# A change to a kernel

A Trainium2 kernel in Tile. Each change is traced through the code before it is run; then its result is given, and at the end why.

## The inputs

From the reference program:

~~~python
kernel_name = 'mk_sandwich_d1_jaxref_r8_67650f'
_drawn_inputs = setup_inputs
def setup_inputs(seed: int=0):
    np.random.seed(seed)
    _w = jnp.asarray
    def _L0_attn_setup():
        import jax, jax.numpy as jnp
        import numpy as np
        B, T, C = (4, 512, 256)
        key = jax.random.key(seed)
        k0, k1, k2, k3 = jax.random.split(key, 4)
        s = 0.02
        x = jax.random.normal(k0, (B, T, C), jnp.float32)
        W_act = jax.random.normal(k1, (C, 2 * C), jnp.float32) * s
        W_val = jax.random.normal(k2, (C, C), jnp.float32) * s
        W_rec = jax.random.normal(k3, (C, 2 * C), jnp.float32) * s
        return {'x': x, 'W_act': W_act, 'W_val': W_val, 'W_rec': W_rec}
    _L0_attn_in = _L0_attn_setup()
    def _L0_ffn_setup():
        import jax, jax.numpy as jnp
        import numpy as np
        B, S, H = (2, 64, 256)
        E, I, K = (64, 176, 6)
        NS = 2
        SH_I = I * NS
        key = jax.random.key(seed)
        ks = jax.random.split(key, 6)
        s = 0.02
        return {'hidden_states': jax.random.normal(ks[0], (B, S, H), jnp.float32), 'gate_w': jax.random.normal(ks[1], (E, H), jnp.float32) * s, 'experts_w1': jax.random.normal(ks[2], (E, I, H), jnp.float32) * s, 'experts_w2': jax.random.normal(ks[3], (E, H, I), jnp.float32) * s, 'shared_gate_up': jax.random.normal(ks[4], (2 * SH_I, H), jnp.float32) * s, 'shared_down': jax.random.normal(ks[5], (H, SH_I), jnp.float32) * s}
    _L0_ffn_in = _L0_ffn_setup()
    _d = {'L0_attn_x': _L0_attn_in['x'], 'L0_attn_W_act': _L0_attn_in['W_act'], 'L0_attn_W_val': _L0_attn_in['W_val'], 'L0_attn_W_rec': _L0_attn_in['W_rec'], 'L0_ffn_gate_w': _L0_ffn_in['gate_w'], 'L0_ffn_experts_w1': _L0_ffn_in['experts_w1'], 'L0_ffn_experts_w2': _L0_ffn_in['experts_w2'], 'L0_ffn_shared_gate_up': _L0_ffn_in['shared_gate_up'], 'L0_ffn_shared_down': _L0_ffn_in['shared_down']}
    _x0 = _d['L0_attn_x']
    _d['L0_attn_x'] = jax.random.normal(jax.random.fold_in(jax.random.key(seed), 1), (2, 512, 256), dtype=_x0.dtype)
    del _x0
    return _d
def setup_inputs(seed=0):
    import zlib
    import numpy as np
    out = dict(_drawn_inputs(seed))
    spreads = {}
    factors = {}
    for name, (base, spread) in spreads.items():
        noise = np.random.default_rng([zlib.crc32(name.encode()), seed]).standard_normal(out[name].shape)
        drawn = base * np.exp(spread * noise) if base else spread * noise
        out[name] = jnp.asarray(drawn.astype(out[name].dtype))
    for name, factor in factors.items():
        out[name] = (out[name] * factor).astype(out[name].dtype)
    return out
~~~

## The kernel

This version passes the check below.

~~~python
from contextlib import ExitStack
import concourse.bass as bass
import concourse.tile as tile
from concourse import mybir
from concourse.bass import ts
from concourse.masks import make_identity
from concourse._compat import with_exitstack
F32 = mybir.dt.float32
BF16 = mybir.dt.bfloat16
I32 = mybir.dt.int32
U32 = mybir.dt.uint32
AF = mybir.ActivationFunctionType
ALU = mybir.AluOpType
AX = mybir.AxisListType
P = 128
B, T, C = 2, 512, 256
NT = B * T
NTT = NT // P
TPB = T // P
KC = C // P
E, I, TOPK = 64, 176, 6
IB = I - P
SH = 352
EPS = 1e-5
SH_CHUNKS = [(0, 128), (128, 128), (256, 96)]
CAP = NT
NOV = NT * TOPK // P
FLOAT = 1
G = 2
NG = E // G
DEST = C + E
ROW = DEST + E
WROW = 2 * I + C
SEL = 131072.0
MAGIC = 12582912.0
NEG = -3.0e38
GONE = -3.3e38
FAR = 1048576.0
ORDERED = {mybir.EngineType.PE, mybir.EngineType.DVE, mybir.EngineType.Activation, mybir.EngineType.SP}
SYNC = mybir.DependencyInfo(mybir.DependencyClass.Sync, mybir.DependencyReason.DATA)
@with_exitstack
def block_kernel(ctx: ExitStack, tc, x, w_act, w_rec, w_val, gate, wa, wb, wb_one, sh_gu, sh_dn, out):
    nc = tc.nc
    const = ctx.enter_context(tc.tile_pool(name="const", bufs=1))
    data = ctx.enter_context(tc.tile_pool(name="data", bufs=1))
    stat = ctx.enter_context(tc.tile_pool(name="stat", bufs=4))
    FIRST, SECOND = 7, 3
    wpool = ctx.enter_context(tc.tile_pool(name="wpool", bufs=FIRST))
    dram = ctx.enter_context(tc.tile_pool(name="dram", bufs=1, space=bass.MemoryType.DRAM))
    ps = ctx.enter_context(tc.tile_pool(name="ps", bufs=7, space=bass.MemoryType.PSUM))
    mix_stack = ExitStack()
    work = mix_stack.enter_context(tc.tile_pool(name="work", bufs=2))
    mix = mix_stack.enter_context(tc.tile_pool(name="mix", bufs=1))
    x_sb = data.tile([P, NTT, C], F32, name="x_sb")
    for b in range(B):
        nc.sync.dma_start(x_sb[:, ts(b, TPB), :], x[b].rearrange("(i p) c -> p i c", p=P))
    w_act_sb = mix.tile([P, 4, C], F32, name="w_act_sb")
    nc.sync.dma_start(w_act_sb, w_act.rearrange("(k p) c -> p k c", p=P))
    w_rec_sb = mix.tile([P, 4, C], F32, name="w_rec_sb")
    nc.sync.dma_start(w_rec_sb, w_rec.rearrange("(k p) c -> p k c", p=P))
    w_val_sb = mix.tile([P, 2, C], F32, name="w_val_sb")
    nc.sync.dma_start(w_val_sb, w_val.rearrange("r p c -> p r c"))
    gate_sb = const.tile([P, KC, E], F32, name="gate_sb")
    nc.sync.dma_start(gate_sb, gate.rearrange("(k p) e -> p k e", p=P))
    sh_gu_sb = const.tile([P, KC, 2 * SH], F32, name="sh_gu_sb")
    nc.sync.dma_start(sh_gu_sb, sh_gu.rearrange("(k p) j -> p k j", p=P))
    sh_dn_sb = const.tile([P, len(SH_CHUNKS), C], F32, name="sh_dn_sb")
    for j, (o, n) in enumerate(SH_CHUNKS):
        nc.sync.dma_start(sh_dn_sb[:n, j, :], sh_dn[o : o + n, :])
    weights = {}
    def load_weights(g, pool):
        wa_sb = pool.tile([P, G, WROW], F32, tag="wa", name="wa_sb")
        nc.sync.dma_start(wa_sb, wa[g * G : (g + 1) * G].rearrange("g p r -> p g r"))
        wb_sb = pool.tile([G * IB, G, C], F32, tag="wb", name="wb_sb")
        nc.sync.dma_start(wb_sb, wb[g])
        weights[g] = (wa_sb, wb_sb)
    ident = const.tile([P, P], F32, name="ident")
    make_identity(nc, ident)
    eps_sb = const.tile([P, 1], F32, name="eps_sb")
    nc.gpsimd.memset(eps_sb, EPS)
    upper = const.tile([P, P], BF16, name="upper")
    nc.gpsimd.memset(upper, 1.0)
    nc.gpsimd.affine_select(
        out=upper, in_=upper, compare_op=ALU.is_ge, fill=0.0, base=0, pattern=[[1, P]],
        channel_multiplier=-1,
    )
    ones = const.tile([P, P], BF16, name="ones")
    nc.gpsimd.memset(ones, 1.0)
    big = const.tile([P, P], BF16, name="big")
    nc.gpsimd.memset(big, 0.0)
    nc.gpsimd.affine_select(
        out=big, in_=big, compare_op=ALU.not_equal, fill=SEL, base=0, pattern=[[-1, P]],
        channel_multiplier=1,
    )
    iota_i = const.tile([P, P], I32, name="iota_i")
    nc.gpsimd.iota(iota_i, pattern=[[1, P]], base=0, channel_multiplier=0)
    iota_f = const.tile([P, P], F32, name="iota_f")
    nc.gpsimd.tensor_copy(iota_f, iota_i)
    part_i = const.tile([P, 1], I32, name="part_i")
    nc.gpsimd.iota(part_i, pattern=[[0, 1]], base=0, channel_multiplier=1)
    part_f = const.tile([P, 1], F32, name="part_f")
    nc.gpsimd.tensor_copy(part_f, part_i)
    where = const.tile([P, NTT, 2], BF16, name="where")
    nc.gpsimd.tensor_scalar(where[:, :, 0], iota_f[:, :NTT], 1.0, None, ALU.add)
    nc.gpsimd.tensor_copy(where[:, :, 1], part_f.to_broadcast([P, NTT]))
    ecap = const.tile([P, TPB, E], BF16, name="ecap")
    nc.gpsimd.memset(ecap, 0.0)
    for i in range(TPB):
        nc.gpsimd.tensor_scalar(ecap[0:1, i, :], iota_f[0:1, :E], float(CAP), None, ALU.mult)
    blank = const.tile([P, ROW], F32, name="blank")
    nc.gpsimd.memset(blank[:, :DEST], 0.0)
    nc.gpsimd.iota(blank[:, DEST:].bitcast(I32), pattern=[[0, E]], base=int(FAR), channel_multiplier=0)
    xs_d = dram.tile([E * CAP, ROW], F32, name="xs_d")
    xs_v = xs_d.rearrange("(e r) c -> r e c", e=E)
    for e in range(0, E, 16):
        nc.sync.dma_start(xs_v[:P, e : e + 16, :], blank.unsqueeze(1).to_broadcast([P, 16, ROW]))
    tok_d = dram.tile([NT, ROW], F32, name="tok_d")
    tok_v = tok_d.rearrange("(i p) c -> p i c", p=P)
    for g in range(FIRST):
        load_weights(g, wpool)
    tok = data.tile([P, NTT, ROW], F32, name="tok")
    first_i = const.tile([P, NTT], I32, name="first_i")
    for i in range(NTT):
        nc.gpsimd.iota(
            first_i[:, i : i + 1],
            pattern=[[0, 1]],
            base=TOPK * (i * P - i % TPB) - 1,
            channel_multiplier=TOPK,
        )
    first_f = const.tile([P, NTT], F32, name="first_f")
    nc.gpsimd.tensor_copy(first_f, first_i)
    y_d = dram.tile([NT * TOPK, C], F32, name="y_d")
    y_sh = data.tile([P, NTT, C], F32, name="y_sh")
    def layernorm(dst, src, n):
        mv = stat.tile([P, TPB, 2], F32, tag="mv", name="mv")
        for i in range(n):
            st = stat.tile([P, 6], F32, tag="st", name="st")
            nc.vector.bn_stats(st, src[:, i, :])
            nc.vector.bn_aggr(mv[:, i, :], st)
        sd = stat.tile([P, TPB], F32, tag="sd", name="sd")
        nc.scalar.activation(sd[:, :n], mv[:, :n, 1], AF.Sqrt, bias=eps_sb)
        rstd = stat.tile([P, TPB], F32, tag="rstd", name="rstd")
        nc.vector.reciprocal(rstd[:, :n], sd[:, :n])
        for i in range(n):
            nc.vector.tensor_scalar(
                dst[:, i, :], src[:, i, :], mv[:, i, 0:1], rstd[:, i : i + 1], ALU.subtract, ALU.mult
            )
    def to_channel_major(dst_of, src):
        for k in range(KC):
            pt = ps.tile([P, T], F32, tag="ps", name="pt")
            for i in range(TPB):
                nc.tensor.transpose(pt[:, ts(i, P)], src[:, i, ts(k, P)], ident)
            nc.vector.tensor_copy(dst_of(k), pt)
    xnT = mix.tile([P, KC, B, T + 1], F32, name="xnT")
    nc.gpsimd.memset(xnT[:, :, :, 0:1], 0.0)
    for b in range(B):
        xn = work.tile([P, TPB, C], F32, tag="tok", name="xn", bufs=2)
        layernorm(xn, x_sb[:, ts(b, TPB), :], TPB)
        to_channel_major(lambda k: xnT[:, k, b, 1 : T + 1], xn)
    z = mix.tile([P, 2, B, T], F32, name="z")
    for b in range(B):
        for ri in range(2):
            pz = ps.tile([P, T], F32, tag="ps", name="pz")
            for kk in range(4):
                o = kk // KC
                nc.tensor.matmul(
                    pz,
                    w_act_sb[:, kk, ts(ri, P)],
                    xnT[:, kk % KC, b, o : o + T],
                    start=(kk == 0),
                    stop=(kk == 3),
                )
            nc.vector.tensor_scalar_max(z[:, ri, b, :], pz, 0.0)
        nc.scalar.activation(z[:, :, b, :], z[:, :, b, :], AF.Sigmoid)
    r4 = mix.tile([P, NTT, C], F32, name="r4")
    for i in range(0, NTT, 2):
        pr = ps.tile([P, 2, C], F32, tag="ps", name="pr")
        for j in range(2):
            b, t0 = (i + j) // TPB, ((i + j) % TPB) * P
            for kk in range(4):
                o = t0 + kk // KC
                nc.tensor.matmul(
                    pr[:, j, :],
                    xnT[:, kk % KC, b, o : o + P],
                    w_rec_sb[:, kk, :],
                    start=(kk == 0),
                    stop=(kk == 3),
                )
        rr = r4[:, i : i + 2, :]
        nc.vector.tensor_scalar_max(rr, pr, 0.0)
        nc.scalar.activation(rr, rr, AF.Sigmoid)
        nc.scalar.activation(rr, rr, AF.Square)
        nc.scalar.activation(rr, rr, AF.Square)
    t1 = mix.tile([P, NT], F32, name="t1")
    mm = mix.tile([P, NT], F32, name="mm")
    cm = mix.tile([P, NT], F32, name="cm")
    rm = mix.tile([P, NT], F32, name="rm")
    zf = z.rearrange("p r b t -> p r (b t)")
    for b in range(B):
        s = ts(b, T)
        nc.vector.tensor_mul(mm[:, s], zf[:, 0, s], zf[:, 0, s])
        nc.gpsimd.tensor_mul(t1[:, s], zf[:, 1, s], zf[:, 1, s])
        nc.vector.tensor_add(mm[:, s], mm[:, s], t1[:, s])
        nc.vector.tensor_tensor_scan(cm[:, s], mm[:, s], mm[:, s], 0.0, ALU.max, ALU.max)
        nc.scalar.activation(mm[:, s], cm[:, s], AF.Sqrt)
        nc.vector.reciprocal(rm[:, s], mm[:, s])
        nc.vector.tensor_mul(mm[:, s], rm[:, s], rm[:, s])
        nc.vector.tensor_mul(mm[:, s], mm[:, s], cm[:, s])
        nc.vector.tensor_scalar(mm[:, s], mm[:, s], -0.5, 1.5, ALU.mult, ALU.add)
        nc.vector.tensor_mul(rm[:, s], rm[:, s], mm[:, s])
        for ri in range(2):
            nc.vector.tensor_mul(zf[:, ri, s], zf[:, ri, s], rm[:, s])
    for d in range(T.bit_length() - 1):
        h = 1 << d
        n = NT // (2 * h)
        zb = zf.rearrange("p r (n w h) -> p r n w h", w=2, h=h)
        up = zb[:, :, :, 1, :]
        m1 = mix.tile([P, 2, n, h], F32, tag="m1", name="m1", bufs=2)
        m2 = mix.tile([P, 2, n, h], F32, tag="m2", name="m2", bufs=2)
        for ri, m in ((0, m1), (1, m2)):
            last = zb[:, ri, :, 0, h - 1 : h]
            for rj in range(2):
                nc.vector.tensor_mul(m[:, rj], up[:, rj], last.to_broadcast([P, n, h]))
        nc.vector.tensor_sub(up[:, 0], m1[:, 0], m2[:, 1])
        nc.vector.tensor_add(up[:, 1], m1[:, 1], m2[:, 0])
    x1 = data.tile([P, NTT, C], F32, name="x1")
    x2T = data.tile([P, KC, NT], F32, name="x2T")
    hsh = data.tile([P, len(SH_CHUNKS), NT], F32, name="hsh")
    sel = data.tile([P, NTT, E], BF16, name="sel")
    lg = data.tile([P, NTT, E + 10], F32, name="lg")
    nc.gpsimd.memset(lg[:, :, E : E + 2], NEG)
    rank = data.tile([P, NTT, E], F32, name="rank")
    slot_i = data.tile([P, NTT, TOPK], I32, name="slot_i")
    cnt = ps.tile([P, E], F32, tag="cnt", name="cnt", bufs=1)
    scatters = []
    def shared_up(j, b):
        o, n = SH_CHUNKS[j]
        pg = ps.tile([P, T], F32, tag="ps", name="pg")
        pu = ps.tile([P, T], F32, tag="ps", name="pu")
        for pp, off in ((pg, o), (pu, SH + o)):
            for k in range(KC):
                nc.tensor.matmul(
                    pp[:n, :],
                    sh_gu_sb[:, k, off : off + n],
                    x2T[:, k, ts(b, T)],
                    start=(k == 0),
                    stop=(k == KC - 1),
                )
        hT = hsh[:, j, ts(b, T)]
        nc.scalar.activation(hT[:n, :], pg[:n, :], AF.Silu)
        nc.vector.tensor_mul(hT[:n, :], hT[:n, :], pu[:n, :])
    def shared_down(b):
        for i in range(0, TPB, 2):
            psh = ps.tile([P, 2, C], F32, tag="ps", name="psh")
            for u in range(2):
                for j, (o, n) in enumerate(SH_CHUNKS):
                    nc.tensor.matmul(
                        psh[:, u, :],
                        hsh[:n, j, ts(b * TPB + i + u, P)],
                        sh_dn_sb[:n, j, :],
                        start=(j == 0),
                        stop=(j == len(SH_CHUNKS) - 1),
                    )
            nc.scalar.copy(y_sh[:, b * TPB + i : b * TPB + i + 2, :], psh)
    for b in range(B):
        bt = ts(b, TPB)
        y = work.tile([P, TPB, C], F32, tag="tok", name="y", bufs=2)
        for i in range(0, TPB, 2):
            pv = ps.tile([P, 2, C], F32, tag="ps", name="pv")
            for j in range(2):
                for ri in range(2):
                    nc.tensor.matmul(
                        pv[:, j, :],
                        z[:, ri, b, ts(i + j, P)],
                        w_val_sb[:, ri, :],
                        start=(ri == 0),
                        stop=(ri == 1),
                    )
            nc.vector.tensor_mul(y[:, i : i + 2, :], pv, r4[:, b * TPB + i : b * TPB + i + 2, :])
        x1b = x1[:, bt, :]
        layernorm(y, y, TPB)
        nc.vector.tensor_add(x1b, x_sb[:, bt, :], y)
        x2 = tok[:, bt, :C]
        layernorm(x2, x1b, TPB)
        to_channel_major(lambda k: x2T[:, k, ts(b, T)], x2)
        pl = ps.tile([P, TPB, E], F32, tag="ps", name="pl")
        for i in range(TPB):
            for k in range(KC):
                nc.tensor.matmul(
                    pl[:, i, :],
                    x2T[:, k, ts(b * TPB + i, P)],
                    gate_sb[:, k, :],
                    start=(k == 0),
                    stop=(k == KC - 1),
                )
        lb = lg[:, bt, :]
        nc.vector.tensor_copy(lb[:, :, :E], pl)
        for i in range(TPB):
            nc.vector.max(lb[:, i, E + 2 :], lb[:, i, :E])
        nc.vector.memset(lb[:, :, E + 8 :], NEG)
        rest = work.tile([P, TPB, E + 2], F32, tag="rest", name="rest", bufs=2)
        for i in range(TPB):
            nc.vector.match_replace(rest[:, i, :], lb[:, i, E + 2 :], lb[:, i, : E + 2], GONE)
        selb = sel[:, bt, :]
        nc.vector.tensor_scalar(selb, rest[:, :, :E], (NEG + GONE) / 2, None, ALU.is_lt)
        ex = work.tile([P, TPB, E + 8], F32, tag="ex", name="ex", bufs=2)
        nc.vector.tensor_tensor(
            ex, lb[:, :, : E + 8], lb[:, :, E + 2 : E + 3].to_broadcast([P, TPB, E + 8]), ALU.subtract
        )
        nc.scalar.activation(ex, ex, AF.Exp)
        code = ps.tile([P, TPB, E], F32, tag="ps", name="code")
        nc.tensor.matmul(code, upper, selb, start=True, stop=False)
        for j in range(b * TPB):
            nc.tensor.matmul(
                code, ones, sel[:, j : j + 1, :].to_broadcast([P, TPB, E]), start=False, stop=False
            )
        for j in range(TPB - 1):
            nc.tensor.matmul(
                code[:, j + 1 :, :],
                ones,
                sel[:, b * TPB + j : b * TPB + j + 1, :].to_broadcast([P, TPB - 1 - j, E]),
                start=False,
                stop=False,
            )
        nc.tensor.matmul(code, ones, ecap, start=False, stop=False)
        nc.tensor.matmul(code, big, selb, start=False, stop=True)
        for j in range(TPB):
            first, last = b == 0 and j == 0, b == B - 1 and j == TPB - 1
            nc.tensor.matmul(cnt, ones, sel[:, b * TPB + j, :], start=first, stop=last)
        nc.scalar.copy(rank[:, bt, :], code)
        slot = stat.tile([P, TPB, 8], F32, tag="slot", name="slot", bufs=2)
        for i in range(TPB):
            nc.vector.max(slot[:, i, :], code[:, i, :])
        nc.vector.tensor_scalar(slot_i[:, bt, :], slot[:, :, :TOPK], -(SEL + 1.0), None, ALU.add)
        tsum = stat.tile([P, TPB], F32, tag="tsum", name="tsum")
        nc.vector.tensor_reduce(tsum, ex[:, :, E + 2 :], AX.X, ALU.add)
        nc.vector.reciprocal(tsum, tsum)
        upto = work.tile([P, TPB, E], F32, tag="upto", name="upto", bufs=2)
        flat = selb.rearrange("p i e -> p (i e)")
        nc.vector.tensor_tensor_scan(upto.rearrange("p i e -> p (i e)"), flat, flat, 0.0, ALU.add, ALU.max)
        nc.vector.tensor_add(
            tok[:, bt, DEST:].bitcast(I32), upto, first_f[:, bt].unsqueeze(2).to_broadcast([P, TPB, E])
        )
        nc.vector.tensor_mul(tok[:, bt, C:DEST], ex[:, :, :E], tsum.unsqueeze(2).to_broadcast([P, TPB, E]))
        nc.sync.dma_start(tok_v[:, bt, :], tok[:, bt, :])
        for i in range(b * TPB, (b + 1) * TPB):
            for k in range(TOPK):
                ins = nc.gpsimd.indirect_dma_start(
                    out=xs_d[:, :],
                    out_offset=bass.IndirectOffsetOnAxis(ap=slot_i[:, i, k : k + 1].bitcast(U32), axis=0),
                    in_=tok[:, i, :],
                    in_offset=None,
                ).ins
                tc.declare_no_dep(ins, group="scatters", reason="slots are distinct")
                tc.add_to_no_dep_group("scatters", ins)
                scatters.append(ins)
    order = ExitStack()
    order.enter_context(tc.manual_schedule(engines=ORDERED))
    for b in range(B):
        for j in range(len(SH_CHUNKS)):
            shared_up(j, b)
        shared_down(b)
    mix_stack.close()
    moe = ctx.enter_context(tc.tile_pool(name="moe", bufs=1))
    hstack = ExitStack()
    wpool2 = hstack.enter_context(tc.tile_pool(name="wpool2", bufs=SECOND))
    hpool = hstack.enter_context(tc.tile_pool(name="hpool", bufs=2))
    for g in range(FIRST, FIRST + SECOND):
        load_weights(g, wpool2)
    cnt_sb = moe.tile([P, E], F32, name="cnt_sb")
    nc.vector.tensor_copy(cnt_sb, cnt)
    ext = moe.tile([P, E], F32, name="ext")
    nc.vector.tensor_scalar(ext, cnt_sb, 1.0, 1.0 / P, ALU.max, ALU.mult)
    nc.vector.tensor_scalar(ext, ext, -64.5 / P, MAGIC, ALU.add, ALU.add)
    nc.vector.tensor_scalar(ext, ext, -MAGIC, None, ALU.add)
    ovi = moe.tile([P, E], F32, name="ovi")
    nc.vector.tensor_tensor_scan(ovi, ext, ext, 0.0, ALU.add, ALU.max)
    base = moe.tile([P, E], F32, name="base")
    nc.vector.tensor_sub(base, ext, ovi)
    nc.vector.tensor_scalar(base, base, float(P), float(P), ALU.mult, ALU.add)
    def further(now, f):
        eid = stat.tile([P, 1], F32, tag="eid", name="eid")
        at = stat.tile([P, E], F32, tag="at", name="at")
        nc.vector.tensor_scalar(at, now, 0.0, None, ALU.is_le, ALU.add, accum_out=eid)
        nc.vector.tensor_scalar(eid, eid, float(E - 1), None, ALU.min)
        one = hpool.tile([P, E], F32, tag="one", name="one")
        nc.vector.tensor_scalar(one, iota_f[:, :E], eid, None, ALU.is_equal)
        ia = stat.tile([P, 1], I32, tag="ia", name="ia")
        nc.vector.scalar_tensor_tensor(ia, eid, float(P), part_f, ALU.mult, ALU.add)
        ib = stat.tile([P, 1], I32, tag="ib", name="ib")
        nc.vector.scalar_tensor_tensor(ib, eid, float(IB), part_f, ALU.mult, ALU.add)
        pick = hpool.tile([P, NTT, E], F32, tag="pick", name="pick", bufs=1)
        start = stat.tile([P, 1], F32, tag="start", name="start")
        nc.vector.tensor_mul(pick[:, 0, :], f, one)
        nc.vector.tensor_reduce(start, pick[:, 0, :], AX.X, ALU.add)
        nc.vector.scalar_tensor_tensor(start, eid, float(CAP), start, ALU.mult, ALU.add)
        nc.vector.tensor_mul(pick, rank, one.unsqueeze(1).to_broadcast([P, NTT, E]))
        at_slot = stat.tile([P, NTT], F32, tag="at_slot", name="at_slot")
        nc.vector.tensor_reduce(at_slot, pick, AX.X, ALU.add)
        nc.vector.tensor_scalar(at_slot, at_slot, start, -(SEL + 1.0), ALU.subtract, ALU.add)
        tab = ps.tile([P, 2], F32, tag="ps", name="tab")
        for i in range(NTT):
            place = hpool.tile([P, P], BF16, tag="place", name="place", bufs=2)
            nc.vector.tensor_scalar(place, iota_f, at_slot[:, i : i + 1], None, ALU.is_equal)
            nc.tensor.matmul(tab, place, where[:, i, :], start=(i == 0), stop=(i == NTT - 1))
        tab_sb = stat.tile([P, 2], F32, tag="tab_sb", name="tab_sb")
        nc.vector.tensor_copy(tab_sb, tab)
        row = stat.tile([P, 1], F32, tag="row", name="row")
        nc.vector.scalar_tensor_tensor(
            row, tab_sb[:, 0:1], float(P), tab_sb[:, 1:2], ALU.mult, ALU.add
        )
        none = stat.tile([P, 1], F32, tag="none", name="none")
        nc.vector.tensor_scalar(none, row, 1.0, FAR, ALU.is_lt, ALU.mult)
        src = stat.tile([P, 1], I32, tag="src", name="src")
        nc.vector.scalar_tensor_tensor(src, row, -float(P), none, ALU.add, ALU.add)
        wa_f = hpool.tile([P, WROW], F32, tag="wa_f", name="wa_f", bufs=1)
        nc.gpsimd.indirect_dma_start(
            out=wa_f,
            out_offset=None,
            in_=wa.rearrange("e p r -> (e p) r"),
            in_offset=bass.IndirectOffsetOnAxis(ap=ia.bitcast(U32), axis=0),
        )
        wb_f = hpool.tile([IB, C], F32, tag="wb_f", name="wb_f", bufs=1)
        nc.gpsimd.indirect_dma_start(
            out=wb_f,
            out_offset=None,
            in_=wb_one.rearrange("e p r -> (e p) r"),
            in_offset=bass.IndirectOffsetOnAxis(ap=ib[:IB].bitcast(U32), axis=0),
        )
        xg = hpool.tile([P, ROW], F32, tag="xg_f", name="xg_f", bufs=1)
        nc.gpsimd.tensor_copy(xg, blank)
        nc.gpsimd.indirect_dma_start(
            out=xg,
            out_offset=None,
            in_=tok_d[:, :],
            in_offset=bass.IndirectOffsetOnAxis(ap=src.bitcast(U32), axis=0),
            bounds_check=NT - 1,
            oob_is_err=False,
        )
        yield
        two = hpool.tile([P, E], F32, tag="two", name="two", bufs=1)
        nc.vector.tensor_mul(two, xg[:, C:DEST], one)
        wt = stat.tile([P, 1], F32, tag="wt", name="wt")
        nc.vector.tensor_reduce(wt, two, AX.X, ALU.add)
        nc.vector.tensor_mul(two, xg[:, DEST:].bitcast(I32), one)
        to = stat.tile([P, 1], F32, tag="to", name="to")
        nc.vector.tensor_reduce(to, two, AX.X, ALU.add)
        to_i = stat.tile([P, 1], I32, tag="to_i", name="to_i")
        nc.vector.tensor_copy(to_i, to)
        yield
        px = ps.tile([P, KC, P], F32, tag="ps", name="px")
        for k in range(KC):
            nc.tensor.transpose(px[:, k, :], xg[:, ts(k, P)], ident)
        xT = hpool.tile([P, KC, P], F32, tag="xT_f", name="xT_f", bufs=1)
        nc.vector.tensor_copy(xT, px)
        yield
        ph = ps.tile([P, I], F32, tag="ps", name="ph")
        for k in range(KC):
            nc.tensor.matmul(ph, xT[:, k, :], wa_f[:, ts(k, I)], start=(k == 0), stop=(k == KC - 1))
        h = hpool.tile([P, I], F32, tag="h_f", name="h_f", bufs=1)
        nc.scalar.activation(h, ph, AF.Silu)
        yield
        pt = ps.tile([P, 2, P], F32, tag="ps", name="pht")
        nc.tensor.transpose(pt[:, 0, :], h[:, :P], ident)
        nc.tensor.transpose(pt[:IB, 1, :], h[:, P:], ident)
        hT = hpool.tile([P, 2, P], F32, tag="hT_f", name="hT_f", bufs=1)
        nc.vector.tensor_copy(hT[:, 0, :], pt[:, 0, :])
        nc.vector.tensor_copy(hT[:IB, 1, :], pt[:IB, 1, :])
        yield
        py = ps.tile([P, C], F32, tag="ps", name="py")
        nc.tensor.matmul(py, hT[:, 0, :], wa_f[:, 2 * I :], start=True, stop=False)
        nc.tensor.matmul(py, hT[:IB, 1, :], wb_f, start=False, stop=True)
        y = hpool.tile([P, C], F32, tag="y_f", name="y_f", bufs=1)
        nc.scalar.activation(y, py, AF.Copy, scale=wt)
        collect(y, to_i)
        yield
    def after_scatters(ins):
        for w in scatters:
            tc.add_manual_dep(ins, w.name, SYNC, reason="reads what every scatter wrote")
    puts = []
    def collect(y, rows):
        ins = nc.gpsimd.indirect_dma_start(
            out=y_d[:, :],
            out_offset=bass.IndirectOffsetOnAxis(ap=rows.bitcast(U32), axis=0),
            in_=y,
            in_offset=None,
            bounds_check=TOPK * NT - 1,
            oob_is_err=False,
        ).ins
        tc.declare_no_dep(ins, group="puts", reason="rows of y_d are disjoint")
        tc.add_to_no_dep_group("puts", ins)
        puts.append(ins)
    def load(g):
        xg = hpool.tile([P, G, ROW], F32, tag="xg", name="xg", bufs=5)
        after_scatters(nc.sync.dma_start(xg, xs_v[:P, g * G : (g + 1) * G, :]).ins)
        return xg
    def turn(xg, g):
        px = ps.tile([P, G, KC, P], F32, tag="ps", name="px")
        for q in range(G):
            for k in range(KC):
                nc.tensor.transpose(px[:, q, k, :], xg[:, q, ts(k, P)], ident)
        cols = hpool.tile([P, 2, G], F32, tag="cols", name="cols", bufs=12)
        flat = xg.rearrange("p q r -> p (q r)")
        for u, o in enumerate((C + g * G, DEST + g * G)):
            nc.vector.tensor_copy(cols[:, u, :].bitcast(I32), flat[:, o : o + ROW + 2 : ROW + 1].bitcast(I32))
        xT = hpool.tile([P, G, KC, P], F32, tag="xT", name="xT")
        nc.vector.tensor_copy(xT, px)
        return xT, cols
    def up(xT, w1s):
        ph = ps.tile([P, G, I], F32, tag="ps", name="ph")
        for q, w1 in enumerate(w1s):
            for k in range(KC):
                nc.tensor.matmul(
                    ph[:, q, :], xT[:, q, k, :], w1[:, ts(k, I)], start=(k == 0), stop=(k == KC - 1)
                )
        h = hpool.tile([P, G * I], F32, tag="h", name="h")
        nc.scalar.activation(h[:, : G * P].rearrange("p (q c) -> p q c", q=G), ph[:, :, :P], AF.Silu)
        nc.scalar.activation(h[:, G * P :].rearrange("p (q c) -> p q c", q=G), ph[:, :, P:], AF.Silu)
        return h
    def turn_h(h):
        pt = ps.tile([P, G + 1, P], F32, tag="ps", name="pht")
        for q in range(G):
            nc.tensor.transpose(pt[:, q, :], h[:, ts(q, P)], ident)
        nc.tensor.transpose(pt[: G * IB, G, :], h[:, G * P :], ident)
        hT = hpool.tile([P, G + 1, P], F32, tag="hT", name="hT")
        nc.vector.tensor_copy(hT[:, :G, :], pt[:, :G, :])
        nc.vector.tensor_copy(hT[: G * IB, G, :], pt[: G * IB, G, :])
        return hT
    def down(hT, w2s, wts, rows):
        py = ps.tile([P, G, C], F32, tag="ps", name="py")
        for q, (w2a, w2b) in enumerate(w2s):
            nc.tensor.matmul(py[:, q, :], hT[:, q, :], w2a, start=True, stop=False)
            nc.tensor.matmul(py[:, q, :], hT[: G * IB, G, :], w2b, start=False, stop=True)
        y = hpool.tile([P, G, C], F32, tag="y", name="y", bufs=6)
        for q in range(G):
            nc.scalar.activation(y[:, q, :], py[:, q, :], AF.Copy, scale=wts[q])
            collect(y[:, q, :], rows[q])
    def in_one_go(steps):
        for _ in steps:
            pass
    floats = []
    for f in range(FLOAT):
        now, at = ovi, base
        if f:
            now = moe.tile([P, E], F32, tag="now", name="now")
            nc.vector.tensor_scalar(now, ovi, -float(f), None, ALU.add)
            at = moe.tile([P, E], F32, tag="off", name="off")
            nc.vector.tensor_scalar(at, base, float(f * P), None, ALU.add)
        floats.append(further(now, at))
        next(floats[f])
    def float_step(n):
        f, step = divmod(n - 2, 5)
        if 0 <= f < FLOAT:
            next(floats[f])
    AHEAD = 4
    xgs, xTs, hs, hTs, cols = {}, {}, {}, {}, {}
    for g in range(AHEAD):
        xgs[g] = load(g)
    loaded = FIRST + SECOND
    for n in range(NG + 2):
        if n + AHEAD < NG:
            xgs[n + AHEAD] = load(n + AHEAD)
        if 0 <= n - 2 < NG:
            hTs[n - 2] = turn_h(hs.pop(n - 2))
        if n < NG:
            xTs[n], cols[n] = turn(xgs.pop(n), n)
        float_step(n)
        if 0 <= n - 1 < NG:
            wa_sb, wb_sb = weights[n - 1]
            hs[n - 1] = up(xTs.pop(n - 1), [wa_sb[:, q, : 2 * I] for q in range(G)])
        if 0 <= n - 2 < NG:
            m = n - 2
            wa_sb, wb_sb = weights[m]
            col = cols.pop(m)
            down(
                hTs.pop(m),
                [(wa_sb[:, q, 2 * I :], wb_sb[:, q, :]) for q in range(G)],
                [col[:, 0, q : q + 1] for q in range(G)],
                [col[:, 1, q : q + 1] for q in range(G)],
            )
            if loaded < NG:
                load_weights(loaded, wpool2 if FIRST <= m < FIRST + SECOND else wpool)
                loaded += 1
    order.close()
    total = stat.tile([P, 1], I32, tag="total", name="total")
    nc.vector.tensor_scalar(total, ovi[:, E - 1 : E], -float(FLOAT), 0.0, ALU.add, ALU.max)
    ovr = moe.tile([P, E], F32, name="ovr")
    nc.vector.tensor_scalar(ovr, ovi, -float(FLOAT), None, ALU.add)
    off = moe.tile([P, E], F32, name="offr")
    nc.vector.tensor_scalar(off, base, float(FLOAT * P), None, ALU.add)
    left = nc.values_load(total[0:1, 0:1], min_val=0, max_val=NOV)
    with tc.For_i(0, left, 1):
        in_one_go(further(ovr, off))
        nc.vector.tensor_scalar(ovr, ovr, -1.0, None, ALU.add)
        nc.vector.tensor_scalar(off, off, float(P), None, ALU.add)
    hstack.close()
    tpool = ctx.enter_context(tc.tile_pool(name="tpool", bufs=3))
    y_v = y_d.rearrange("(i p k) c -> p i k c", k=TOPK, p=P)
    for i in range(NTT):
        yk = tpool.tile([P, TOPK, C], F32, tag="yk", name="yk", bufs=NTT)
        ins = (nc.sync if i % 2 == 0 else nc.scalar).dma_start(yk, y_v[:, i]).ins
        for w in puts:
            tc.add_manual_dep(ins, w.name, SYNC, reason="reads what every block wrote")
        nc.vector.tensor_add(yk[:, :3, :], yk[:, :3, :], yk[:, 3:, :])
        po = ps.tile([P, C], F32, tag="ps", name="po")
        nc.tensor.matmul(po, ident, y_sh[:, i, :], start=True, stop=False)
        for k in range(3):
            nc.tensor.matmul(po, ident, yk[:, k, :], start=False, stop=(k == 2))
        mv = stat.tile([P, 2], F32, tag="mv_o", name="mv_o")
        st = stat.tile([P, 6], F32, tag="st", name="st")
        nc.vector.bn_stats(st, po)
        nc.vector.bn_aggr(mv, st)
        rstd = stat.tile([P, 1], F32, tag="rstd_o", name="rstd_o")
        nc.scalar.activation(rstd, mv[:, 1:2], AF.Sqrt, bias=eps_sb)
        nc.vector.reciprocal(rstd, rstd)
        shift = stat.tile([P, 1], F32, tag="shift", name="shift")
        nc.vector.scalar_tensor_tensor(shift, mv[:, 0:1], -1.0, rstd, ALU.mult, ALU.mult)
        o_sb = tpool.tile([P, C], F32, tag="o_sb", name="o_sb", bufs=4)
        nc.scalar.activation(o_sb, po, AF.Identity, bias=shift, scale=rstd)
        nc.gpsimd.tensor_add(o_sb, o_sb, x1[:, i, :])
        b, t0 = i // TPB, (i % TPB) * P
        nc.sync.dma_start(out[b, t0 : t0 + P, :], o_sb)
def kernel(**inputs):
    import numpy as np
    import concourse.bacc as bacc
    from concourse.bass_utils import run_bass_kernel_spmd
    a = {k: np.asarray(v) for k, v in inputs.items()}
    w1 = a["L0_ffn_experts_w1"].reshape(E, I, KC, P).transpose(0, 3, 2, 1).reshape(E, P, KC * I)
    w2 = a["L0_ffn_experts_w2"].transpose(0, 2, 1)
    wb = np.zeros((NG, G, IB, G, C), np.float32)
    for q in range(G):
        wb[:, q, :, q, :] = w2[:, P:].reshape(NG, G, IB, C)[:, q]
    arrays = {
        "x": a["L0_attn_x"],
        "w_act": a["L0_attn_W_act"].reshape(P, 2, 2 * C).transpose(2, 1, 0).reshape(2 * C, C),
        "w_rec": a["L0_attn_W_rec"].T,
        "w_val": a["L0_attn_W_val"].reshape(C, P, 2).transpose(2, 1, 0),
        "gate": a["L0_ffn_gate_w"].T,
        "wa": np.concatenate([w1, w2[:, :P]], axis=2),
        "wb": wb.reshape(NG, G * IB, G, C),
        "wb_one": w2[:, P:],
        "sh_gu": a["L0_ffn_shared_gate_up"].T,
        "sh_dn": a["L0_ffn_shared_down"].T,
    }
    arrays = {f"in_{k}": np.ascontiguousarray(v) for k, v in arrays.items()}
    nc = bacc.Bacc("TRN2", target_bir_lowering=False, num_devices=1)
    args = [
        nc.dram_tensor(k, v.shape, mybir.dt.from_np(v.dtype), kind="ExternalInput").ap()
        for k, v in arrays.items()
    ]
    args.append(nc.dram_tensor("out", (B, T, C), F32, kind="ExternalOutput").ap())
    with tile.TileContext(nc) as tc:
        block_kernel(tc, *args)
    r = run_bass_kernel_spmd(nc, [arrays], core_ids=[0])
    return r.results[0]["out"]
~~~

## The check

Each version is built for the chip and then run in the instruction-level simulator with its race detector on. The run must end, and the outputs must be finite and agree with the reference within bounds. A version can fail by a data race, a semaphore race, a deadlock, NaN or inf, wrong values, a read of memory that it has not written, or a refusal by the build. The simulator fills memory that was never written with NaN and refuses most reads of bytes that still belong to an earlier tile. Tile gives a tile its slot at its first write; tiles of one tag take their slots in the order in which the code first writes them, while other ready work may be reordered; a deadlock over slots is found when the kernel is built.

## Change 1, to the kernel above

~~~diff
--- before.py
+++ after.py
@@ -538,6 +538,19 @@
     def in_one_go(steps):
         for _ in steps:
             pass
+    order.close()
+    total = stat.tile([P, 1], I32, tag="total", name="total")
+    nc.vector.tensor_scalar(total, ovi[:, E - 1 : E], -float(FLOAT), 0.0, ALU.add, ALU.max)
+    ovr = moe.tile([P, E], F32, name="ovr")
+    nc.vector.tensor_scalar(ovr, ovi, -float(FLOAT), None, ALU.add)
+    off = moe.tile([P, E], F32, name="offr")
+    nc.vector.tensor_scalar(off, base, float(FLOAT * P), None, ALU.add)
+    left = nc.values_load(total[0:1, 0:1], min_val=0, max_val=NOV)
+    with tc.For_i(0, left, 1):
+        in_one_go(further(ovr, off))
+        nc.vector.tensor_scalar(ovr, ovr, -1.0, None, ALU.add)
+        nc.vector.tensor_scalar(off, off, float(P), None, ALU.add)
+    order.enter_context(tc.manual_schedule(engines=ORDERED))
     floats = []
     for f in range(FLOAT):
         now, at = ovi, base
@@ -582,17 +595,6 @@
                 load_weights(loaded, wpool2 if FIRST <= m < FIRST + SECOND else wpool)
                 loaded += 1
     order.close()
-    total = stat.tile([P, 1], I32, tag="total", name="total")
-    nc.vector.tensor_scalar(total, ovi[:, E - 1 : E], -float(FLOAT), 0.0, ALU.add, ALU.max)
-    ovr = moe.tile([P, E], F32, name="ovr")
-    nc.vector.tensor_scalar(ovr, ovi, -float(FLOAT), None, ALU.add)
-    off = moe.tile([P, E], F32, name="offr")
-    nc.vector.tensor_scalar(off, base, float(FLOAT * P), None, ALU.add)
-    left = nc.values_load(total[0:1, 0:1], min_val=0, max_val=NOV)
-    with tc.For_i(0, left, 1):
-        in_one_go(further(ovr, off))
-        nc.vector.tensor_scalar(ovr, ovr, -1.0, None, ALU.add)
-        nc.vector.tensor_scalar(off, off, float(P), None, ALU.add)
     hstack.close()
     tpool = ctx.enter_context(tc.tile_pool(name="tpool", bufs=3))
     y_v = y_d.rearrange("(i p k) c -> p i k c", k=TOPK, p=P)
~~~

### Trace

1. Hunks, in diff order.
- Hunk 1 puts after `in_one_go`: `order.close()`, tiles `total` (stat), `ovr` and `offr` (moe), `values_load`, the `For_i` over `further(ovr, off)`, then a second `order.enter_context(tc.manual_schedule(engines=ORDERED))`. It touches every hpool and stat tag of `further`, PSUM tag `ps`, DRAM `tok_d` and `y_d`, and the list `puts`.
- Hunk 2 removes the same block from after the main loop. The final `order.close()` stays.

2. Names at the new place. `further` reads `ovi`, `base`, `rank`, `where`, `iota_f`, `part_f`, `blank`, `ident`, `wa`, `wb_one` and `tok_d`. `ovi` and `base` are finished by `nc.vector.tensor_scalar(base, base, float(P), float(P), ...)` above it. `collect` and `puts` are defined before `load`, and `in_one_go` just above. Every name exists and is written before its read.

3. Does the loop need anything from the main phase? It gathers from `tok_d`, written by `nc.sync.dma_start(tok_v[:, bt, :], tok[:, bt, :])` for b=0 and b=1, both earlier and tracked normally. It never reads `xs_d`, so it does not need `after_scatters`. Closed.

4. Arithmetic of the split. `ovr = ovi - 1` and `off = base + 128`, with `left = max(ovi[63] - 1, 0)`. If `ovi[63]` is 0 or 1, `left` is 0 and the body is skipped. If it is 3, `left` is 2: trip 0 serves overflow block 1 with offset +128, trip 1 serves block 2 with +256. Block 0 is still served by `floats[0]`, which takes `now, at = ovi, base`. Does the loop alter those? It decrements only `ovr` and raises only `off`, separate moe tiles. When `ovi[63]` is 0, `floats[0]` clamps `eid` to 63, and `base` at 63 is 128. No rank matches such a slot, so `row` is 0, `none` is FAR, and the gather leaves `blank`. Its destination FAR is above `TOPK * NT - 1` and is dropped. Unchanged.

5. `y_d` order. Loop puts now precede the 64 main puts and the float's puts. Are they allowed to be unordered? All sit in group "puts", and each destination row is a token-and-choice index: `first_f` plus `upto` gives a distinct number for each selected pair. Main blocks take ranks 0..127 of each expert, the float and loop later ranks, so rows are disjoint. No write depends on a previous value. The final reads carry manual edges to every entry of `puts`, the loop's included, as its append happens while tracing. Closed.

6. Edges that now cross the loop. `load(g)` adds Sync edges to 48 scatters, all traced before the loop; the reads are traced after it. The loop resets semaphores at the back edge, after a drain and an all-engine barrier. Could a read wait for a count already cleared? Tile emits these waits, and edges from `puts` to the final reads crossed the loop likewise. Weight loads for g=0..9 are also outstanding at the loop and read by `up` later; they are tracked RAW edges. The generated waits themselves are not printed; nothing printed drops them.

7. Slots. Tags `pick`, `xg_f`, `wa_f`, `wb_f`, `two`, `xT_f`, `h_f`, `hT_f`, `y_f` have one buffer. Does any live tile hold one over the loop? `floats[0]` is created afterwards by `next(floats[f])`; before it no hpool tile has been written. `in_one_go` exhausts the generator, so each loop tile has its last reader inside the body. Afterwards `floats[0]` takes `pick` freely. PSUM: seven `ps` slots plus `cnt`; the shared phase's `psh` tiles are read by `nc.scalar.copy` before the loop, so slots are free. No cycle with SP: the `xg` loads are traced after the loop, and loading weights 10 upwards still follows `down(0)`.

8. Space. No new tile, tag or count; `ovr` and `offr` are in the same bufs=1 pool, and the stat tags are the same. Sums do not move.

9. Scheduling contexts. `order.close()` empties the ExitStack, which accepts another context afterwards. A fresh `manual_schedule` object is entered, and the old closing line ends it before `hstack.close()`. The dynamic loop stays outside manual ordering, as its body needs nothing from it. Within the reopened section, n=0 does load(4), turn(0); n=1 load(5), turn(1), up(0); n=2 load(6), turn_h(0), turn(2), float_step, up(1), down(0), load_weights(10); n=33 turn_h(31), down(31): the same chain. float_step(2..6) drives the five remaining yields, all float puts before the final reads.

10. Operands. `values_load` reads int32 `total[0:1, 0:1]`, written by VectorE just before it; all instructions in the moved block keep their operands and engines. Nothing newly touches PSUM from GpSimd.

11. Weighing. The change reorders independent work: overflow blocks from the second on run before the main groups. The riskiest new access is the `xs_d` read after the loop against scatters before it, closed by `tc.add_manual_dep(ins, w.name, SYNC, ...)` in `after_scatters`. The remaining doubt is the builder's treatment of a second manual section after a loop. The forecast is a pass, with the loss of overlap as the only cost.

Verdict before the run: it passes the check (chance of passing: 88 in 100).

### Result

The version passed the check. It also gave the right result on a Trainium2 chip.

## Why change 1 passed

A near version deadlocked:

~~~text
DeadlockException: Deadlock detected!
Tile xg_1159 (needed by I-1160, InstDMACopy from kernel.py::495) is waiting for a slot of tag 'xg' (without tag= or offset=, a tile's tag is its name) of pool 'hpool' (bufs=5); all of that tag's slots are held by xg_1139, xg_1141, xg_1143, xg_1145, xg_1147.
Tile wa_f_1089 (needed by I-1025, BassTileLoopBlock from kernel.py::559) is waiting for a slot of tag 'wa_f' (without tag= or offset=, a tile's tag is its name) of pool 'hpool' (bufs=1); all of that tag's slots are held by wa_f_991.
If the tiles on a line above must be live at the same time, raise bufs= for their tag or give some of them another tag.
[cut]
~~~

From that version to this one:

~~~diff
--- before.py
+++ after.py
@@ -539,14 +539,4 @@
         for _ in steps:
             pass
-    floats = []
-    for f in range(FLOAT):
-        now, at = ovi, base
-        if f:
-            now = moe.tile([P, E], F32, tag="now", name="now")
-            nc.vector.tensor_scalar(now, ovi, -float(f), None, ALU.add)
-            at = moe.tile([P, E], F32, tag="off", name="off")
-            nc.vector.tensor_scalar(at, base, float(f * P), None, ALU.add)
-        floats.append(further(now, at))
-        next(floats[f])
     order.close()
     total = stat.tile([P, 1], I32, tag="total", name="total")
@@ -562,4 +552,14 @@
         nc.vector.tensor_scalar(off, off, float(P), None, ALU.add)
     order.enter_context(tc.manual_schedule(engines=ORDERED))
+    floats = []
+    for f in range(FLOAT):
+        now, at = ovi, base
+        if f:
+            now = moe.tile([P, E], F32, tag="now", name="now")
+            nc.vector.tensor_scalar(now, ovi, -float(f), None, ALU.add)
+            at = moe.tile([P, E], F32, tag="off", name="off")
+            nc.vector.tensor_scalar(at, base, float(f * P), None, ALU.add)
+        floats.append(further(now, at))
+        next(floats[f])
     def float_step(n):
         f, step = divmod(n - 2, 5)
~~~

The easiest place to break was the one-buffer tags of `further`, among them `wa_f`. The moved loop runs `in_one_go(further(ovr, off))`, which needs those slots, while `floats[0]` is a generator that stops at its first `yield` with its `wa_f` still to be read by later steps. Here the line `order.enter_context(tc.manual_schedule(engines=ORDERED))` and then `floats.append(further(now, at))` and `next(floats[f])` come after the loop. The loop therefore finds `wa_f` free and exhausts its own generator before the float claims the slot.

The near version started the float before the loop. Its message shows the loop block waiting for `wa_f_1089` while `wa_f_991` holds the only slot. The readers of `wa_f_991` come from `float_step`, traced after the loop, and need tiles of tags such as `two` and `xT_f`, which the loop body first writes earlier in the code, so neither could advance. The `xg_1159` line, with five `xg` slots held, is likely a consequence: the `turn` calls that free those slots also come after the loop and write tiles of tag `ps`, as the loop body does.

The deciding rule comes from the code (`bufs=1`, a suspended generator) and the message. In the original kernel the float steps at n = 2 to 6 finished before the loop, which protected it.

The trace in hindsight. The forecast was right. Step 7 decided it: it asked whether a live tile holds a one-buffer tag across the loop, and answered with the float being created afterwards. The recounts hold: 48 scatters, 64 main puts, six yields with five left for `float_step`, and a last trip at n = 33. Step 11 named the `xs_d` read as the riskiest access, while the near run points to the `wa_f` slot of step 7. Steps 6 and 9 rested on unprinted builder behaviour, namely waits across the loop and a second manual section; the pass shows that both held for this program on the inputs of the check, and the chip run also gave the right result. The number of trips the loop made is not printed, so waits across a taken back edge may not have been exercised. The "loss of overlap" in step 11 is a guess, not run.

To carry over. When a dynamic loop is moved relative to a generator that pauses at a `yield`, list the one-buffer tags the paused part still holds and check that the loop body does not need them before the later steps release them.
